# A change to a kernel

A Trainium2 kernel in Tile for eight cores. Each change is traced through the code before it is run; then its result is given, and at the end why.

## The inputs

From the reference program:

~~~python
kernel_name = 'mk_flamingo_gated_d1_seqx_r8_948102'
~~~

The reference program's inputs, by name, type and shape, before any split over the cores:

~~~text
x: bfloat16 [16, 256, 128]
ctx_1024: bfloat16 [16, 1601, 128]
g_xattn: bfloat16 [1]
g_ffn: bfloat16 [1]
L0_xattn_Wq: bfloat16 [16, 128, 8]
L0_xattn_Wk: bfloat16 [16, 128, 8]
L0_xattn_Wv: bfloat16 [16, 128, 8]
L0_xattn_Wo: bfloat16 [128, 128]
L0_ffn_router_w: bfloat16 [8, 128]
L0_ffn_w1: bfloat16 [8, 512, 128]
L0_ffn_b1: bfloat16 [8, 512]
L0_ffn_w2: bfloat16 [8, 128, 512]
L0_ffn_b2: bfloat16 [8, 128]
~~~

## The kernel

This version passes the check below.

~~~python
import concourse.bass as bass
import concourse.tile as tile
from concourse import mybir
from concourse.masks import make_identity
F32 = mybir.dt.float32
BF = mybir.dt.bfloat16
I32 = mybir.dt.int32
U32 = mybir.dt.uint32
A = mybir.AluOpType
AF = mybir.ActivationFunctionType
AX = mybir.AxisListType
M = 1601
MT = 12
LIMIT = 64.0
def input_shard_spec():
    c = ("core_a", "core_b", "hbm")
    return {"x": (c, None, None), "ctx_1024": (c, None, None)}
def kernel(tc, ins, outs):
    nc = tc.nc
    x, ctx, out = ins["x"], ins["ctx_1024"], outs[0]
    from contextlib import ExitStack
    with ExitStack() as es:
        P = es.enter_context(tc.sbuf_pool(name="const", bufs=1))
        W = es.enter_context(tc.sbuf_pool(name="work", bufs=2))
        PP = es.enter_context(tc.sbuf_pool(name="probs", bufs=5))
        PS = es.enter_context(tc.psum_pool(name="ps", bufs=2))
        PO = es.enter_context(tc.psum_pool(name="po", bufs=1))
        def S_tile(dt=F32):
            return PS.tile([128, 3, 512 if dt == F32 else 1024], dt, name="S", tag="S")
        def m_tile(dt=F32):
            return PO.tile([128, 512 if dt == F32 else 1024], dt, name="m", tag="m")
        xs = P.tile([128, 4, 128], BF, name="xs")
        wn = P.tile([48, 128, 8], BF, name="wn")
        cs = [P.tile([128, MT, 128], BF, name=f"cs{b}") for b in range(2)]
        ctl = [P.tile([65, 128], BF, name=f"ctl{b}") for b in range(2)]
        def ctx_view(b):
            return ctx[b, 0:1536, :].rearrange("(p t) d -> p t d", t=MT)
        xv = x.rearrange("b (p i) d -> p b i d", p=128)
        xsv = xs[:].rearrange("p (b i) d -> p b i d", b=2)
        nc.sync.dma_start(out=xsv, in_=xv)
        nc.scalar.dma_start(out=wn[0:16], in_=ins["L0_xattn_Wq"][:, :, :])
        nc.sync.dma_start(out=cs[0][:, 0:4, :], in_=ctx_view(0)[:, 0:4, :])
        nc.scalar.dma_start(out=wn[16:32], in_=ins["L0_xattn_Wk"][:, :, :])
        nc.scalar.dma_start(out=wn[32:48], in_=ins["L0_xattn_Wv"][:, :, :])
        nc.sync.dma_start(out=cs[0][:, 4:12, :], in_=ctx_view(0)[:, 4:12, :])
        nc.sync.dma_start(out=ctl[0][:], in_=ctx[0, 1536:1601, :])
        nc.sync.dma_start(out=cs[1][:], in_=ctx_view(1))
        nc.sync.dma_start(out=ctl[1][:], in_=ctx[1, 1536:1601, :])
        won = P.tile([128, 128], BF, name="won")
        nc.sync.dma_start(out=won[:], in_=ins["L0_xattn_Wo"][:, :])
        rwn = P.tile([8, 128], BF, name="rwn")
        nc.sync.dma_start(out=rwn[:], in_=ins["L0_ffn_router_w"][:, :])
        b1n = P.tile([32, 128], BF, name="b1n")
        nc.sync.dma_start(out=b1n[:], in_=ins["L0_ffn_b1"].rearrange("e (t p) -> (e t) p", p=128))
        b2n = P.tile([8, 128], BF, name="b2n")
        nc.sync.dma_start(out=b2n[:], in_=ins["L0_ffn_b2"][:, :])
        gg = P.tile([128, 2], BF, name="gg")
        nc.sync.dma_start(out=gg[:, 0:1], in_=ins["g_xattn"][None, :].to_broadcast((128, 1)))
        nc.sync.dma_start(out=gg[:, 1:2], in_=ins["g_ffn"][None, :].to_broadcast((128, 1)))
        w1n = P.tile([128, 32, 128], BF, name="w1n")
        nc.sync.dma_start(out=w1n[:], in_=ins["L0_ffn_w1"].rearrange("e (t p) c -> p (e t) c", p=128))
        w2n = P.tile([128, 8, 512], BF, name="w2n")
        nc.sync.dma_start(out=w2n[:], in_=ins["L0_ffn_w2"].rearrange("e c h -> c e h"))
        ident = P.tile([128, 128], BF, name="ident")
        make_identity(nc, ident[:])
        epsc = P.tile([128, 4], F32, name="epsc")
        nc.gpsimd.memset(epsc[:], -0.5)
        ec = P.tile([128, 8], F32, name="ec")
        nc.gpsimd.memset(ec[:], 2.718281828459045)
        m16 = P.tile([128, 16], BF, name="m16")
        nc.gpsimd.memset(m16[:], 1.0)
        nc.gpsimd.affine_select(m16[:], m16[:], compare_op=A.is_ge, fill=0.0, base=0, pattern=[[-8, 16]], channel_multiplier=1)
        nc.gpsimd.affine_select(m16[:], m16[:], compare_op=A.is_ge, fill=0.0, base=7, pattern=[[8, 16]], channel_multiplier=-1)
        m4 = P.tile([128, 4], BF, name="m4")
        with nc.allow_low_precision(reason="0/1 sums"):
            nc.vector.tensor_reduce(m4[:], m16[:].rearrange("p (r h) -> p h r", r=4), AX.X, A.add)
        im = P.tile([64, 16], BF, name="im")
        nc.gpsimd.tensor_copy(im[0:32, :], ident[0:32, 0:16])
        nc.gpsimd.tensor_copy(im[32:64, :], ident[32:64, 32:48])
        on16 = P.tile([16, 128], BF, name="on16")
        nc.gpsimd.memset(on16[:], 1.0)
        it8 = P.tile([128, 8], F32, name="it8")
        nc.gpsimd.iota(it8[:], pattern=[[1, 8]], base=0, channel_multiplier=0, allow_small_or_imprecise_dtypes=True)
        tg = P.tile([128, 2], F32, name="tg")
        VF = [P.tile([128, MT, 16, 9], BF, name=f"VF{b}") for b in range(2)]
        VA = [P.tile([128, 16, 9], BF, name=f"VA{b}") for b in range(2)]
        VB = [P.tile([128, 16, 9], BF, name=f"VB{b}") for b in range(2)]
        Vl = P.tile([64, 16, 9], BF, name="Vl")
        for b in range(2):
            nc.gpsimd.memset(VF[b][:, :, :, 8], 1.0)
            nc.gpsimd.memset(VA[b][:], 0.0)
            nc.gpsimd.memset(VB[b][:], 0.0)
            nc.gpsimd.memset(VA[b][0:64, :, 8], 1.0)
            nc.gpsimd.memset(VB[b][64:128, :, 8], 1.0)
        nc.gpsimd.tensor_copy(Vl[:, :, 8], im[:])
        kl = [P.tile([128, 32], BF, name=f"kl{b}") for b in range(2)]
        for b in range(2):
            nc.gpsimd.memset(kl[b][:], 0.0)
        wt = P.tile([128, 3, 16, 8], BF, name="wt")
        wps = m_tile(BF)
        for e in range(8):
            nc.tensor.transpose(wps[:, e * 48 : (e + 1) * 48], wn[:, :, e], ident[0:48, 0:48])
        for i in range(3):
            nc.vector.tensor_copy(
                wt[:, i], wps[:, 0:384].rearrange("p (e w h) -> p w h e", e=8, w=3)[:, i]
            )
        wq, wk, wv = (wt[:, i].rearrange("p h e -> p (h e)") for i in range(3))
        def layernorm(src, dst, n):
            st = W.tile([128, n, 6], F32, name="st", tag="st")
            mv = W.tile([128, n, 2], F32, name="mv", tag="mv")
            rs = W.tile([128, n], F32, name="rs", tag="rs")
            for i in range(n):
                nc.vector.bn_stats(st[:, i], src[:, i])
            for i in range(n):
                nc.vector.bn_aggr(mv[:, i], st[:, i])
            nc.gpsimd.tensor_scalar(rs[:], mv[:, :, 1], 1e-5, 0.0, A.add, A.add)
            nc.gpsimd.tensor_tensor(rs[:], rs[:], epsc[:, 0:n], A.pow)
            for i in range(n):
                nc.vector.tensor_scalar(dst[:, i], src[:, i], mv[:, i, 0:1], rs[:, i : i + 1], A.subtract, A.mult)
        xn = P.tile([128, 4, 128], BF, name="xn")
        xnT = P.tile([128, 512], BF, name="xnT")
        qT = P.tile([128, 512], BF, name="qT")
        qb = [P.tile([128, 4, 128], BF, name=f"qb{u}") for u in range(4)]
        def q_proj(b, mk):
            layernorm(xs[:, 2 * b : 2 * b + 2], xn[:, 2 * b : 2 * b + 2], 2)
            yield
            t = mk(BF)
            for i in range(2):
                nc.tensor.transpose(t[:, i * 128 : (i + 1) * 128], xn[:, 2 * b + i], ident[:])
            s = slice(256 * b, 256 * b + 256)
            nc.vector.tensor_copy(xnT[:, s], t[:, 0:256])
            yield
            t = mk(F32)
            nc.tensor.matmul(t[:, 0:256], lhsT=wq, rhs=xnT[:, s], start=True, stop=True)
            nc.vector.tensor_copy(qT[:, s], t[:, 0:256])
            yield
            for i in range(2):
                u = 2 * b + i
                nc.vector.tensor_tensor(
                    qb[u][:],
                    qT[:, u * 128 : (u + 1) * 128].unsqueeze(1).to_broadcast((128, 4, 128)),
                    m4[:].unsqueeze(2).to_broadcast((128, 4, 128)),
                    A.mult,
                )
                yield
        ctxT = [P.tile([128, M], BF, name=f"ctxT{b}") for b in range(2)]
        kT = [P.tile([128, M], BF, name=f"kT{b}") for b in range(2)]
        def kv_chunk(b, t0, n, mk, cp):
            t = mk(BF)
            s = slice(128 * t0, 128 * (t0 + n))
            for i in range(n):
                nc.tensor.transpose(t[:, i * 128 : (i + 1) * 128], cs[b][:, t0 + i], ident[:])
            cp(ctxT[b][:, s], t[:, 0 : 128 * n])
            yield
            t = mk(F32)
            nc.tensor.matmul(t[:, 0 : 128 * n], lhsT=wk, rhs=ctxT[b][:, s], start=True, stop=True)
            cp(kT[b][:, s], t[:, 0 : 128 * n])
            yield
            t = mk(F32)
            for i in range(n):
                nc.tensor.matmul(
                    t[:, i * 128 : (i + 1) * 128], lhsT=ctxT[b][:, 128 * (t0 + i) : 128 * (t0 + i + 1)], rhs=wv,
                    start=True, stop=True,
                )
            for i in range(0, n, 2):
                nc.vector.tensor_copy(
                    VF[b][:, t0 + i : t0 + i + 2, :, 0:8],
                    t[:, i * 128 : i * 128 + 256].rearrange("p (t h e) -> p t h e", t=2, h=16),
                )
            yield
        def kv_tail(b, mk):
            t = mk(BF)
            nc.tensor.transpose(t[:, 0:65], ctl[b][:], ident[0:65, 0:65])
            nc.vector.tensor_copy(ctxT[b][:, 1536:1601], t[:, 0:65])
            yield
            t = mk(F32)
            nc.tensor.matmul(t[:, 0:65], lhsT=wk, rhs=ctxT[b][:, 1536:1601], start=True, stop=True)
            nc.vector.tensor_copy(kT[b][:, 1536:1601], t[:, 0:65])
            nc.vector.tensor_tensor(
                kl[b][:, 0:16], m16[:], kT[b][:, 1600:1601].to_broadcast((128, 16)), A.mult
            )
            yield
            t = mk(F32)
            for o in (0, 64):
                nc.tensor.matmul(
                    t[o : o + 64, 0:128], lhsT=ctxT[b][:, 1536:1600], rhs=wv, start=True, stop=True
                )
            nc.vector.tensor_copy(VA[b][0:64, :, 0:8], t[0:64, 0:128].rearrange("p (h e) -> p h e", h=16))
            nc.vector.tensor_copy(VB[b][64:128, :, 0:8], t[64:128, 0:128].rearrange("p (h e) -> p h e", h=16))
            yield
            cr = W.tile([128, 32], BF, name="cr", tag="cr")
            nc.vector.tensor_copy(cr[:], ctxT[b][:, 1600:1601].to_broadcast((128, 32)))
            t = mk(F32)
            r = slice(32 * b, 32 * b + 32)
            nc.tensor.matmul(t[r, 0:128], lhsT=cr[:], rhs=wv, start=True, stop=True)
            nc.vector.tensor_tensor(
                Vl[r, :, 0:8],
                t[r, 0:128].rearrange("p (h e) -> p h e", h=16),
                im[r, :].unsqueeze(2).to_broadcast((32, 16, 8)),
                A.mult,
            )
            yield
        woT = P.tile([128, 128], BF, name="woT")
        rwT = P.tile([128, 8], BF, name="rwT")
        w1T = P.tile([128, 32, 128], BF, name="w1T")
        w2T = P.tile([128, 32, 128], BF, name="w2T")
        bd = P.tile([128, 32], F32, name="bd")
        def small_weights():
            nc.scalar.activation(tg[:], gg[:], AF.Tanh)
            t = m_tile(BF)
            nc.tensor.transpose(t[:, 0:128], won[:], ident[:])
            nc.tensor.transpose(t[:, 128:136], rwn[:], ident[0:8, 0:8])
            nc.tensor.transpose(t[:, 136:168], b1n[:], ident[0:32, 0:32])
            nc.vector.tensor_copy(woT[:], t[:, 0:128])
            nc.vector.tensor_copy(rwT[:], t[:, 128:136])
            nc.vector.tensor_copy(bd[:], t[:, 136:168])
            yield
        def ffn_weights():
            sw = P.tile([128, 32], F32, name="sw")
            for j in range(8):
                s = slice(4 * j, 4 * j + 4)
                nc.vector.tensor_reduce(sw[:, s], w1n[:, s], AX.X, A.add)
                nc.gpsimd.tensor_tensor(sw[:, s], bd[:, s], sw[:, s], A.subtract)
                nc.gpsimd.tensor_scalar(sw[:, s], sw[:, s], 1.0 / 128, 0.0, A.mult, A.add)
                nc.gpsimd.tensor_tensor(
                    w1n[:, s], w1n[:, s], sw[:, s].unsqueeze(2).to_broadcast((128, 4, 128)), A.add
                )
                t = m_tile(BF)
                for i in range(4):
                    nc.tensor.transpose(t[:, i * 128 : (i + 1) * 128], w2n[:, j, i * 128 : (i + 1) * 128], ident[:])
                nc.vector.tensor_copy(w2T[:, s], t[:, 0:512])
                yield
            for j in range(8):
                s = slice(4 * j, 4 * j + 4)
                t = m_tile(BF)
                for i in range(4):
                    nc.tensor.transpose(t[:, i * 128 : (i + 1) * 128], w1n[:, 4 * j + i], ident[:])
                nc.vector.tensor_copy(w1T[:, s], t[:, 0:512])
                yield
        flag = P.tile([1, 1], I32, name="flag")
        def bound():
            mx = P.tile([16, 10], F32, name="bmx")
            sq = P.tile([128, 512], BF, name="bsq")
            def one(src, n, col):
                nc.gpsimd.tensor_tensor(sq[:, 0:n], src, src, A.mult)
                t = m_tile(F32)
                nc.tensor.matmul(t[0:16, 0:n], lhsT=m16[:], rhs=sq[:, 0:n], start=True, stop=True)
                nc.vector.tensor_reduce(mx[:, col : col + 1], t[0:16, 0:n], AX.X, A.max)
            one(qT[:], 512, 0)
            yield
            for b in range(2):
                for c in range(4):
                    n = 512 if c < 3 else 65
                    one(kT[b][:, 512 * c : 512 * c + n], n, 1 + 4 * b + c)
                    yield
            km = P.tile([16, 2], F32, name="bkm")
            nc.vector.tensor_reduce(km[:, 0:1], mx[:, 1:9], AX.X, A.max)
            nc.vector.tensor_tensor(km[:, 1:2], km[:, 0:1], mx[:, 0:1], A.mult)
            ok = P.tile([16, 2], BF, name="bok")
            nc.vector.memset(ok[:, 1:2], 1.0)
            nc.vector.tensor_scalar(ok[:, 0:1], km[:, 1:2], (8.0 * LIMIT) ** 2, None, A.is_le)
            yield
            t = m_tile(F32)
            nc.tensor.matmul(t[0:1, 0:1], lhsT=ok[:, 0:1], rhs=ok[:, 1:2], start=True, stop=True)
            nc.vector.tensor_scalar(flag[:], t[0:1, 0:1], 16.0, None, A.is_lt)
            yield
        Osb = [P.tile([128, 16, 9], F32, name=f"Osb{u}") for u in range(4)]
        def bank_list():
            L = []
            for b in range(2):
                ua, ub = 2 * b, 2 * b + 1
                full = lambda u: [("f", u, kt, rg) for kt in range(MT) for rg in range(4)]
                tail = [("t", b, None, rg) for rg in range(4)]
                L += full(ua) + tail + full(ub)
            return L
        def attention(nm=None, bg=None):
            st = {}
            L = bank_list()
            groups = [L[i : i + 3] for i in range(0, len(L), 3)]
            left = {u: 12 * 4 + 5 for u in range(4)}
            p1 = P.tile([64, 256], BF, name="p1", tag="p1")
            tails = {}
            Sg = {}
            def scores(g):
                S = S_tile()
                Sg[g] = S
                for j, (k, u, kt, rg) in enumerate(groups[g]):
                    r = slice(32 * rg, 32 * rg + 32)
                    if k == "f":
                        parts = [(u, 0, 128, kT[u // 2][r, kt * 128 : (kt + 1) * 128])]
                    else:
                        parts = [(2 * u + i, 64 * i, 64, kT[u][r, 1536:1600]) for i in range(2)]
                    for uu, o, n, lhs in parts:
                        nc.tensor.matmul(
                            S[o : o + n, j, :], lhsT=lhs, rhs=qb[uu][r].rearrange("p h q -> p (h q)"),
                            start=True, stop=nm is None, skip_group_check=nm is not None,
                        )
                        if nm is not None:
                            nc.tensor.matmul(
                                S[o : o + n, j, :], lhsT=on16[:, 0:n],
                                rhs=nm[uu][0][:, 4 * rg : 4 * rg + 4].rearrange("p h q -> p (h q)"),
                                start=False, stop=True, skip_group_check=True,
                            )
            def leftover():
                t = m_tile(F32)
                for b in range(2):
                    r = slice(32 * b, 32 * b + 32)
                    nc.tensor.matmul(
                        t[r, 0:256], lhsT=kl[b][:], rhs=qT[:, 256 * b : 256 * b + 256],
                        start=True, stop=nm is None, skip_group_check=nm is not None,
                    )
                    if nm is not None:
                        for i in range(2):
                            nc.tensor.matmul(
                                t[r, 128 * i : 128 * i + 128], lhsT=ident[0:16, 0:32], rhs=nm[2 * b + i][1][:],
                                start=False, stop=True, skip_group_check=True,
                            )
                nc.scalar.activation(p1[:], t[0:64, 0:256], AF.Exp, scale=0.125)
            def pv(u, lhs, rhs, c0, c1):
                if u not in st:
                    st[u] = PO.tile([128, 144], F32, name="O", tag="O")
                    start = True
                else:
                    start = False
                nc.tensor.matmul(st[u][:, c0:c1], lhsT=lhs, rhs=rhs, start=start, stop=True, skip_group_check=True)
            def done(u, n=1):
                left[u] -= n
                if left[u] == 0:
                    nc.vector.tensor_copy(Osb[u][:].rearrange("p h e -> p (h e)"), st[u][:])
                    return True
                return False
            def pv_tail(u):
                b = u // 2
                VV = (VA, VB)[u % 2][b]
                for rg in range(4):
                    Pt, j = tails[(b, rg)]
                    for h in range(4):
                        hh = 4 * rg + h
                        pv(u, Pt[:, j, h * 128 : (h + 1) * 128], VV[:, hh, :], hh * 9, hh * 9 + 9)
                    done(u)
                r = slice(32 * b, 32 * b + 32)
                q0 = 128 * (u % 2)
                pv(u, p1[r, q0 : q0 + 128], Vl[r].rearrange("p h e -> p (h e)"), 0, 144)
                return done(u)
            scores(0)
            scores(1)
            for g in range(len(groups)):
                nb = len(groups[g])
                keep = any(k[0] == "t" for k in groups[g])
                if keep:
                    Pt = P.tile([128, 3, 512], BF, name=f"Pt{g}", tag=f"Pt{g}")
                else:
                    Pt = PP.tile([128, 3, 512], BF, name="Pt", tag="Pt")
                nc.scalar.activation(
                    Pt[:, 0:nb].rearrange("p a b -> p (a b)"), Sg[g][:, 0:nb].rearrange("p a b -> p (a b)"), AF.Exp, scale=0.125
                )
                del Sg[g]
                if g + 2 < len(groups):
                    scores(g + 2)
                if g == 12:
                    leftover()
                for j, (k, u, kt, rg) in enumerate(groups[g]):
                    if k == "t":
                        tails[(u, rg)] = (Pt, j)
                        if rg == 3:
                            if pv_tail(2 * u):
                                yield 2 * u
                        continue
                    if u % 2 == 1 and kt == 0 and rg == 0:
                        pv_tail(u)
                    for h in range(4):
                        hh = 4 * rg + h
                        pv(u, Pt[:, j, h * 128 : (h + 1) * 128], VF[u // 2][:, kt, hh, :], hh * 9, hh * 9 + 9)
                    if done(u):
                        yield u
                yield None
        x1 = P.tile([128, 4, 128], F32, name="x1")
        xn2 = P.tile([128, 4, 128], BF, name="xn2")
        xn2T = P.tile([128, 4, 128], BF, name="xn2T")
        xp1 = P.tile([128, 512], BF, name="xp1")
        cw = P.tile([128, 4, 8], F32, name="cw")
        def post(u):
            rl = W.tile([128, 16], F32, name="rl", tag="rl")
            o = W.tile([128, 16, 8], BF, name="o", tag="o")
            oT = W.tile([128, 128], BF, name="oT", tag="oT")
            nc.vector.reciprocal(rl[:], Osb[u][:, :, 8])
            nc.vector.tensor_tensor(o[:], Osb[u][:, :, 0:8], rl[:].unsqueeze(2).to_broadcast((128, 16, 8)), A.mult)
            yield
            t = m_tile(BF)
            nc.tensor.transpose(t[:, 0:128], o[:].rearrange("p h e -> p (h e)"), ident[:])
            nc.vector.tensor_copy(oT[:], t[:, 0:128])
            yield
            t = m_tile(F32)
            nc.tensor.matmul(t[:, 0:128], lhsT=oT[:], rhs=woT[:], start=True, stop=True)
            nc.vector.scalar_tensor_tensor(x1[:, u], t[:, 0:128], tg[:, 0:1], xs[:, u], A.mult, A.add)
            yield
            layernorm(x1[:, u : u + 1], xn2[:, u : u + 1], 1)
            yield
            t = m_tile(BF)
            nc.tensor.transpose(t[:, 0:128], xn2[:, u], ident[:])
            nc.vector.tensor_copy(xn2T[:, u], t[:, 0:128])
            nc.vector.tensor_scalar(xp1[:, 128 * u : 128 * u + 128], t[:, 0:128], 1.0, None, A.add)
            yield
            t = m_tile(F32)
            nc.tensor.matmul(t[:, 0:8], lhsT=xn2T[:, u], rhs=rwT[:], start=True, stop=True)
            lg = W.tile([128, 8], F32, name="lg", tag="lg")
            nc.vector.tensor_copy(lg[:], t[:, 0:8])
            yield
            v8 = W.tile([128, 8], F32, name="v8", tag="v8")
            i8 = W.tile([128, 8], U32, name="i8", tag="i8")
            if8 = W.tile([128, 2], F32, name="if8", tag="if8")
            nc.vector.max(v8[:], lg[:])
            nc.vector.max_index(i8[:], v8[:], lg[:])
            nc.vector.tensor_copy(if8[:], i8[:, 0:2])
            d8 = W.tile([128, 8], F32, name="d8", tag="d8")
            nc.vector.tensor_scalar(d8[:], v8[:], v8[:, 0:1], None, A.subtract)
            nc.gpsimd.tensor_tensor(d8[:], ec[:], d8[:], A.pow)
            yield
            z = W.tile([128, 4], F32, name="z", tag="z")
            nc.vector.tensor_reduce(z[:, 0:1], d8[:], AX.X, A.add)
            nc.vector.tensor_tensor(z[:, 1:2], d8[:, 0:1], d8[:, 1:2], A.add)
            nc.vector.scalar_tensor_tensor(z[:, 2:3], z[:, 0:1], 1e-8, z[:, 1:2], A.mult, A.add)
            nc.vector.reciprocal(z[:, 3:4], z[:, 2:3])
            c2 = W.tile([128, 2], F32, name="c2", tag="c2")
            nc.vector.tensor_scalar(c2[:], d8[:, 0:2], z[:, 3:4], tg[:, 1:2], A.mult, A.mult)
            yield
            oh = W.tile([128, 8], F32, name="oh", tag="oh")
            nc.vector.tensor_scalar(oh[:], it8[:], if8[:, 0:1], c2[:, 0:1], A.is_equal, A.mult)
            nc.vector.tensor_scalar(cw[:, u], it8[:], if8[:, 1:2], c2[:, 1:2], A.is_equal, A.mult)
            nc.vector.tensor_tensor(cw[:, u], cw[:, u], oh[:], A.add)
            cb = W.tile([128, 8], BF, name="cb", tag="cb")
            nc.vector.tensor_copy(cb[:], cw[:, u])
            yield
            t = m_tile(BF)
            nc.tensor.transpose(t[0:8, 0:128], cb[:], ident[:])
            cT = W.tile([8, 128], BF, name="cT", tag="cT")
            nc.vector.tensor_copy(cT[:], t[0:8, 0:128])
            yield
            t = m_tile(F32)
            nc.tensor.matmul(t[:, 0:128], lhsT=cT[:], rhs=b2n[:], start=True, stop=True)
            nc.vector.tensor_tensor(x1[:, u], x1[:, u], t[:, 0:128], A.add)
            yield
        ob = P.tile([128, 4, 128], BF, name="ob")
        acc = P.tile([128, 4, 128], F32, name="acc")
        def ffn(u0, n):
            N = 128 * n
            per = 3 // n
            xr = slice(128 * u0, 128 * (u0 + n))
            for e0 in range(0, 8, per):
                ex = list(range(e0, min(8, e0 + per)))
                S = S_tile()
                Sf = S[:].rearrange("p a b -> p (a b)")
                hT = W.tile([128, 1536], BF, name="hT", tag="hT")
                for j, e in enumerate(ex):
                    for t in range(4):
                        c = (4 * j + t) * N
                        while c < (4 * j + t + 1) * N:
                            c1 = min((4 * j + t + 1) * N, (c // 512 + 1) * 512)
                            o = c - (4 * j + t) * N
                            nc.tensor.matmul(
                                Sf[:, c:c1], lhsT=w1T[:, 4 * e + t], rhs=xp1[:, 128 * u0 + o : 128 * u0 + o + c1 - c],
                                start=True, stop=True, skip_group_check=True,
                            )
                            c = c1
                w = len(ex) * 4 * N
                nc.scalar.activation(hT[:, 0:w], Sf[:, 0:w], AF.Gelu_apprx_tanh)
                for j, e in enumerate(ex):
                    t = PO.tile([128, n, 128], F32, name="y", tag="m" if e % 2 else "O")
                    for i in range(n):
                        for k in range(4):
                            c = (4 * j + k) * N + 128 * i
                            nc.tensor.matmul(
                                t[:, i], lhsT=hT[:, c : c + 128], rhs=w2T[:, 4 * e + k], start=k == 0, stop=k == 3
                            )
                    for i in range(n):
                        u = u0 + i
                        src = x1[:, u] if e == 0 else acc[:, u]
                        dst = ob[:, u] if e == 7 else acc[:, u]
                        nc.vector.scalar_tensor_tensor(dst, t[:, i], cw[:, u, e : e + 1], src, A.mult, A.add)
        def row_max():
            nms = []
            for u in range(4):
                b = u // 2
                mx = P.tile([128, 16], F32, name="smx", tag="smx")
                part = P.tile([128, 4], F32, name="spt", tag="spt")
                for h in range(16):
                    rg, hq = h // 4, h % 4
                    r = slice(32 * rg, 32 * rg + 32)
                    for c in range(4):
                        n = 512 if c < 3 else 65
                        t = m_tile(F32)
                        nc.tensor.matmul(t[:, 0:n], lhsT=qb[u][r, hq], rhs=kT[b][r, 512 * c : 512 * c + n], start=True, stop=True)
                        nc.vector.tensor_reduce(part[:, c : c + 1], t[:, 0:n], AX.X, A.max)
                    nc.vector.tensor_reduce(mx[:, h : h + 1], part[:], AX.X, A.max)
                nb = P.tile([128, 16], BF, name="snb", tag="snb")
                nc.vector.tensor_scalar(nb[:], mx[:], -1.0, None, A.mult)
                t = m_tile(BF)
                nc.tensor.transpose(t[0:16, 0:128], nb[:], ident[:])
                nT = P.tile([16, 128], BF, name=f"snT{u}")
                nc.vector.tensor_copy(nT[:], t[0:16, 0:128])
                blk = P.tile([16, 16, 128], BF, name=f"sbk{u}")
                nc.vector.tensor_tensor(
                    blk[:], nT[:].unsqueeze(1).to_broadcast((16, 16, 128)),
                    ident[0:16, 0:16].unsqueeze(2).to_broadcast((16, 16, 128)), A.mult,
                )
                nms.append((blk, nT))
            return nms
        def run(gen):
            for _ in gen:
                pass
        def Sbank(dt):
            t = S_tile(dt)
            return t[:, 0]
        vcp = lambda o, i: nc.vector.tensor_copy(o, i)
        run(kv_chunk(0, 0, 4, Sbank, lambda o, i: nc.scalar.copy(o, i)))
        run(q_proj(0, m_tile))
        def halves(b, t0):
            return [kv_chunk(b, t, 2, m_tile, vcp) for t in range(t0, MT, 2)]
        early = halves(0, 4) + [kv_tail(0, m_tile), q_proj(1, m_tile)] + halves(1, 0) + [kv_tail(1, m_tile)]
        jobs = early + [small_weights(), bound(), ffn_weights()]
        def step():
            while jobs:
                if next(jobs[0], "end") != "end":
                    return
                jobs.pop(0)
        with tc.manual_schedule(engines={mybir.EngineType.PE, mybir.EngineType.Activation}):
            credit = 0.0
            for ev in attention():
                if ev is not None:
                    if ev < 3:
                        jobs.append(post(ev))
                    continue
                credit += 2.0 if jobs and jobs[0] in early else 1.5
                while credit >= 1:
                    step()
                    credit -= 1
            while jobs:
                step()
        v = nc.values_load(
            flag[0:1, 0:1], min_val=0, max_val=1,
            skip_runtime_bounds_check_because="the flag is 0 or 1 by construction",
        )
        with tc.If(v != 0):
            run(attention(row_max()))
            for u in range(3):
                run(post(u))
        every = P.tile([128, 8, 4, 128], BF, name="every")
        ov = out.rearrange("(r b) (p i) d -> p r b i d", r=8, p=128)
        evb = every[:].rearrange("p r (b i) d -> p r b i d", b=2)
        run(post(3))
        ffn(0, 3)
        ffn(3, 1)
        ring = dict(replica_groups=[list(range(8))], sems=1)
        for lo, hi in ((0, 3), (3, 4)):
            dst = every[:, :, lo:hi]
            with tc.collective(shared_outs=[dst], **ring) as cc:
                (recv,) = cc.sems
                cc.remote_dma_broadcast_einops(
                    dst, ob[:, lo:hi], remote_sem=recv, repeat="R p u f -> S p R u f"
                )
                cc.wait_inc(recv, 16, acquire=[dst])
            if lo == 0:
                nc.sync.dma_start(out=ov[:, :, 0], in_=evb[:, :, 0])
                nc.scalar.dma_start(out=ov[:, :, 1, 0], in_=evb[:, :, 1, 0])
            else:
                nc.sync.dma_start(out=ov[:, 0:4, 1, 1], in_=evb[:, 0:4, 1, 1])
                nc.scalar.dma_start(out=ov[:, 4:8, 1, 1], in_=evb[:, 4:8, 1, 1])
~~~

## The check

Each version is built for the chip and then run in the instruction-level simulator with its race detector on. The run must end, and the outputs must be finite and agree with the reference within bounds. A version can fail by a data race, a semaphore race, a deadlock, NaN or inf, wrong values, a read of memory that it has not written, or a refusal by the build. The simulator fills memory that was never written with NaN and refuses most reads of bytes that still belong to an earlier tile. Tile gives a tile its slot at its first write; tiles of one tag take their slots in the order in which the code first writes them, while other ready work may be reordered; a deadlock over slots is found when the kernel is built.

## Change 1, to the kernel above

~~~diff
--- before.py
+++ after.py
@@ -11,7 +11,7 @@
 AX = mybir.AxisListType
 M = 1601
 MT = 12
-LIMIT = 64.0
+LIMIT = 72.0
 def input_shard_spec():
     c = ("core_a", "core_b", "hbm")
     return {"x": (c, None, None), "ctx_1024": (c, None, None)}
@@ -37,12 +37,12 @@
             return ctx[b, 0:1536, :].rearrange("(p t) d -> p t d", t=MT)
         xv = x.rearrange("b (p i) d -> p b i d", p=128)
         xsv = xs[:].rearrange("p (b i) d -> p b i d", b=2)
-        nc.sync.dma_start(out=xsv, in_=xv)
-        nc.scalar.dma_start(out=wn[0:16], in_=ins["L0_xattn_Wq"][:, :, :])
-        nc.sync.dma_start(out=cs[0][:, 0:4, :], in_=ctx_view(0)[:, 0:4, :])
-        nc.scalar.dma_start(out=wn[16:32], in_=ins["L0_xattn_Wk"][:, :, :])
-        nc.scalar.dma_start(out=wn[32:48], in_=ins["L0_xattn_Wv"][:, :, :])
-        nc.sync.dma_start(out=cs[0][:, 4:12, :], in_=ctx_view(0)[:, 4:12, :])
+        nc.scalar.dma_start(out=xsv, in_=xv)
+        for i, n in enumerate(("Wk", "Wq", "Wv")):
+            nc.sync.dma_start(out=wn[16 * i : 16 * i + 16], in_=ins["L0_xattn_" + n][:, :, :])
+        nc.scalar.dma_start(out=cs[0][:, 0:4, :], in_=ctx_view(0)[:, 0:4, :])
+        nc.sync.dma_start(out=cs[0][:, 4:8, :], in_=ctx_view(0)[:, 4:8, :])
+        nc.sync.dma_start(out=cs[0][:, 8:12, :], in_=ctx_view(0)[:, 8:12, :])
         nc.sync.dma_start(out=ctl[0][:], in_=ctx[0, 1536:1601, :])
         nc.sync.dma_start(out=cs[1][:], in_=ctx_view(1))
         nc.sync.dma_start(out=ctl[1][:], in_=ctx[1, 1536:1601, :])
@@ -74,6 +74,8 @@
         m4 = P.tile([128, 4], BF, name="m4")
         with nc.allow_low_precision(reason="0/1 sums"):
             nc.vector.tensor_reduce(m4[:], m16[:].rearrange("p (r h) -> p h r", r=4), AX.X, A.add)
+        m4f = P.tile([128, 4], F32, name="m4f")
+        nc.vector.tensor_copy(m4f[:], m4[:])
         im = P.tile([64, 16], BF, name="im")
         nc.gpsimd.tensor_copy(im[0:32, :], ident[0:32, 0:16])
         nc.gpsimd.tensor_copy(im[32:64, :], ident[32:64, 32:48])
@@ -87,7 +89,6 @@
         VB = [P.tile([128, 16, 9], BF, name=f"VB{b}") for b in range(2)]
         Vl = P.tile([64, 16, 9], BF, name="Vl")
         for b in range(2):
-            nc.gpsimd.memset(VF[b][:, :, :, 8], 1.0)
             nc.gpsimd.memset(VA[b][:], 0.0)
             nc.gpsimd.memset(VB[b][:], 0.0)
             nc.gpsimd.memset(VA[b][0:64, :, 8], 1.0)
@@ -96,15 +97,18 @@
         kl = [P.tile([128, 32], BF, name=f"kl{b}") for b in range(2)]
         for b in range(2):
             nc.gpsimd.memset(kl[b][:], 0.0)
+        def late_constants():
+            for b in range(2):
+                nc.vector.memset(VF[b][:, :, :, 8], 1.0)
         wt = P.tile([128, 3, 16, 8], BF, name="wt")
-        wps = m_tile(BF)
+        wps = PO.tile([128, 1024], BF, name="wps", tag="O")
         for e in range(8):
             nc.tensor.transpose(wps[:, e * 48 : (e + 1) * 48], wn[:, :, e], ident[0:48, 0:48])
         for i in range(3):
             nc.vector.tensor_copy(
                 wt[:, i], wps[:, 0:384].rearrange("p (e w h) -> p w h e", e=8, w=3)[:, i]
             )
-        wq, wk, wv = (wt[:, i].rearrange("p h e -> p (h e)") for i in range(3))
+        wk, wq, wv = (wt[:, i].rearrange("p h e -> p (h e)") for i in range(3))
         def layernorm(src, dst, n):
             st = W.tile([128, n, 6], F32, name="st", tag="st")
             mv = W.tile([128, n, 2], F32, name="mv", tag="mv")
@@ -121,28 +125,30 @@
         xnT = P.tile([128, 512], BF, name="xnT")
         qT = P.tile([128, 512], BF, name="qT")
         qb = [P.tile([128, 4, 128], BF, name=f"qb{u}") for u in range(4)]
-        def q_proj(b, mk):
-            layernorm(xs[:, 2 * b : 2 * b + 2], xn[:, 2 * b : 2 * b + 2], 2)
-            yield
+        def q_proj(u, n, mk, both=False):
+            layernorm(xs[:, u : u + n], xn[:, u : u + n], n)
+            yield 3
             t = mk(BF)
-            for i in range(2):
-                nc.tensor.transpose(t[:, i * 128 : (i + 1) * 128], xn[:, 2 * b + i], ident[:])
-            s = slice(256 * b, 256 * b + 256)
-            nc.vector.tensor_copy(xnT[:, s], t[:, 0:256])
-            yield
+            for i in range(n):
+                nc.tensor.transpose(t[:, i * 128 : (i + 1) * 128], xn[:, u + i], ident[:])
+            s = slice(128 * u, 128 * (u + n))
+            nc.vector.tensor_copy(xnT[:, s], t[:, 0 : 128 * n])
+            yield 1
             t = mk(F32)
-            nc.tensor.matmul(t[:, 0:256], lhsT=wq, rhs=xnT[:, s], start=True, stop=True)
-            nc.vector.tensor_copy(qT[:, s], t[:, 0:256])
-            yield
-            for i in range(2):
-                u = 2 * b + i
+            nc.tensor.matmul(t[:, 0 : 128 * n], lhsT=wq, rhs=xnT[:, s], start=True, stop=True)
+            for i in range(n):
+                src = t[:, i * 128 : (i + 1) * 128]
+                k = 2 if both else 4
                 nc.vector.tensor_tensor(
-                    qb[u][:],
-                    qT[:, u * 128 : (u + 1) * 128].unsqueeze(1).to_broadcast((128, 4, 128)),
-                    m4[:].unsqueeze(2).to_broadcast((128, 4, 128)),
+                    qb[u + i][:, 0:k],
+                    src.unsqueeze(1).to_broadcast((128, k, 128)),
+                    m4[:, 0:k].unsqueeze(2).to_broadcast((128, k, 128)),
                     A.mult,
                 )
-                yield
+                for j in range(k, 4):
+                    nc.scalar.mul(qb[u + i][:, j], src, m4f[:, j : j + 1])
+            nc.vector.tensor_copy(qT[:, s], t[:, 0 : 128 * n])
+            yield 1
         ctxT = [P.tile([128, M], BF, name=f"ctxT{b}") for b in range(2)]
         kT = [P.tile([128, M], BF, name=f"kT{b}") for b in range(2)]
         def kv_chunk(b, t0, n, mk, cp):
@@ -162,11 +168,10 @@
                     t[:, i * 128 : (i + 1) * 128], lhsT=ctxT[b][:, 128 * (t0 + i) : 128 * (t0 + i + 1)], rhs=wv,
                     start=True, stop=True,
                 )
-            for i in range(0, n, 2):
-                nc.vector.tensor_copy(
-                    VF[b][:, t0 + i : t0 + i + 2, :, 0:8],
-                    t[:, i * 128 : i * 128 + 256].rearrange("p (t h e) -> p t h e", t=2, h=16),
-                )
+            nc.vector.tensor_copy(
+                VF[b][:, t0 : t0 + n, :, 0:8].rearrange("p t h e -> p (t h) e"),
+                t[:, 0 : n * 128].rearrange("p (g e) -> p g e", e=8),
+            )
             yield
         def kv_tail(b, mk):
             t = mk(BF)
@@ -250,8 +255,8 @@
             yield
             for b in range(2):
                 for c in range(4):
-                    n = 512 if c < 3 else 65
-                    one(kT[b][:, 512 * c : 512 * c + n], n, 1 + 4 * b + c)
+                    n = 400 if c < 3 else 401
+                    one(kT[b][:, 400 * c : 400 * c + n], n, 1 + 4 * b + c)
                     yield
             km = P.tile([16, 2], F32, name="bkm")
             nc.vector.tensor_reduce(km[:, 0:1], mx[:, 1:9], AX.X, A.max)
@@ -385,27 +390,25 @@
             oT = W.tile([128, 128], BF, name="oT", tag="oT")
             nc.vector.reciprocal(rl[:], Osb[u][:, :, 8])
             nc.vector.tensor_tensor(o[:], Osb[u][:, :, 0:8], rl[:].unsqueeze(2).to_broadcast((128, 16, 8)), A.mult)
-            yield
+            yield 1
             t = m_tile(BF)
             nc.tensor.transpose(t[:, 0:128], o[:].rearrange("p h e -> p (h e)"), ident[:])
             nc.vector.tensor_copy(oT[:], t[:, 0:128])
-            yield
+            yield 1
             t = m_tile(F32)
             nc.tensor.matmul(t[:, 0:128], lhsT=oT[:], rhs=woT[:], start=True, stop=True)
             nc.vector.scalar_tensor_tensor(x1[:, u], t[:, 0:128], tg[:, 0:1], xs[:, u], A.mult, A.add)
-            yield
             layernorm(x1[:, u : u + 1], xn2[:, u : u + 1], 1)
-            yield
+            yield 3
             t = m_tile(BF)
             nc.tensor.transpose(t[:, 0:128], xn2[:, u], ident[:])
             nc.vector.tensor_copy(xn2T[:, u], t[:, 0:128])
             nc.vector.tensor_scalar(xp1[:, 128 * u : 128 * u + 128], t[:, 0:128], 1.0, None, A.add)
-            yield
+            yield 1
             t = m_tile(F32)
             nc.tensor.matmul(t[:, 0:8], lhsT=xn2T[:, u], rhs=rwT[:], start=True, stop=True)
             lg = W.tile([128, 8], F32, name="lg", tag="lg")
             nc.vector.tensor_copy(lg[:], t[:, 0:8])
-            yield
             v8 = W.tile([128, 8], F32, name="v8", tag="v8")
             i8 = W.tile([128, 8], U32, name="i8", tag="i8")
             if8 = W.tile([128, 2], F32, name="if8", tag="if8")
@@ -415,7 +418,6 @@
             d8 = W.tile([128, 8], F32, name="d8", tag="d8")
             nc.vector.tensor_scalar(d8[:], v8[:], v8[:, 0:1], None, A.subtract)
             nc.gpsimd.tensor_tensor(d8[:], ec[:], d8[:], A.pow)
-            yield
             z = W.tile([128, 4], F32, name="z", tag="z")
             nc.vector.tensor_reduce(z[:, 0:1], d8[:], AX.X, A.add)
             nc.vector.tensor_tensor(z[:, 1:2], d8[:, 0:1], d8[:, 1:2], A.add)
@@ -423,23 +425,22 @@
             nc.vector.reciprocal(z[:, 3:4], z[:, 2:3])
             c2 = W.tile([128, 2], F32, name="c2", tag="c2")
             nc.vector.tensor_scalar(c2[:], d8[:, 0:2], z[:, 3:4], tg[:, 1:2], A.mult, A.mult)
-            yield
             oh = W.tile([128, 8], F32, name="oh", tag="oh")
             nc.vector.tensor_scalar(oh[:], it8[:], if8[:, 0:1], c2[:, 0:1], A.is_equal, A.mult)
             nc.vector.tensor_scalar(cw[:, u], it8[:], if8[:, 1:2], c2[:, 1:2], A.is_equal, A.mult)
             nc.vector.tensor_tensor(cw[:, u], cw[:, u], oh[:], A.add)
             cb = W.tile([128, 8], BF, name="cb", tag="cb")
             nc.vector.tensor_copy(cb[:], cw[:, u])
-            yield
+            yield 5
             t = m_tile(BF)
             nc.tensor.transpose(t[0:8, 0:128], cb[:], ident[:])
             cT = W.tile([8, 128], BF, name="cT", tag="cT")
             nc.vector.tensor_copy(cT[:], t[0:8, 0:128])
-            yield
+            yield 1
             t = m_tile(F32)
             nc.tensor.matmul(t[:, 0:128], lhsT=cT[:], rhs=b2n[:], start=True, stop=True)
             nc.vector.tensor_tensor(x1[:, u], x1[:, u], t[:, 0:128], A.add)
-            yield
+            yield 1
         ob = P.tile([128, 4, 128], BF, name="ob")
         acc = P.tile([128, 4, 128], F32, name="acc")
         def ffn(u0, n):
@@ -512,30 +513,46 @@
             t = S_tile(dt)
             return t[:, 0]
         vcp = lambda o, i: nc.vector.tensor_copy(o, i)
-        run(kv_chunk(0, 0, 4, Sbank, lambda o, i: nc.scalar.copy(o, i)))
-        run(q_proj(0, m_tile))
-        def halves(b, t0):
-            return [kv_chunk(b, t, 2, m_tile, vcp) for t in range(t0, MT, 2)]
-        early = halves(0, 4) + [kv_tail(0, m_tile), q_proj(1, m_tile)] + halves(1, 0) + [kv_tail(1, m_tile)]
-        jobs = early + [small_weights(), bound(), ffn_weights()]
-        def step():
-            while jobs:
-                if next(jobs[0], "end") != "end":
+        acp = lambda o, i: nc.scalar.copy(o, i)
+        c0, c1 = kv_chunk(0, 0, 4, Sbank, acp), kv_chunk(0, 4, 4, Sbank, acp)
+        next(c0)
+        next(c0)
+        run(q_proj(0, 1, m_tile, both=True))
+        next(c1)
+        next(c1)
+        late_constants()
+        next(c0)
+        early = [c1, kv_chunk(0, 8, 4, m_tile, vcp), q_proj(1, 1, m_tile), kv_tail(0, m_tile), q_proj(2, 2, m_tile)]
+        early += [kv_chunk(1, t, 3, m_tile, vcp) for t in range(0, MT, 3)] + [kv_tail(1, m_tile)]
+        low = early + [small_weights(), bound(), ffn_weights()]
+        high = []
+        def step(g):
+            for job in high:
+                if job[1] <= g:
+                    k = next(job[0], "end")
+                    if k == "end":
+                        high.remove(job)
+                        continue
+                    job[1] = g + (k or 1)
                     return
-                jobs.pop(0)
+            while low:
+                if next(low[0], "end") != "end":
+                    return
+                low.pop(0)
         with tc.manual_schedule(engines={mybir.EngineType.PE, mybir.EngineType.Activation}):
-            credit = 0.0
+            g = 0
             for ev in attention():
                 if ev is not None:
                     if ev < 3:
-                        jobs.append(post(ev))
+                        p = post(ev)
+                        high.append([p, g + next(p)])
                     continue
-                credit += 2.0 if jobs and jobs[0] in early else 1.5
-                while credit >= 1:
-                    step()
-                    credit -= 1
-            while jobs:
-                step()
+                step(g)
+                g += 1
+            print("left", len(low), len(high))
+            while low or high:
+                step(g)
+                g += 1
         v = nc.values_load(
             flag[0:1, 0:1], min_val=0, max_val=1,
             skip_runtime_bounds_check_because="the flag is 0 or 1 by construction",
~~~

### Trace

1. The diff, hunk by hunk.
- `LIMIT` goes from 64 to 72; it feeds only the `is_le` bound.
- The loads of `xs`, `wn` and `cs[0]` move between the sync and scalar queues. `wn` now holds Wk, Wq, Wv at partitions 0, 16 and 32.
- A new F32 tile `m4f` [128,4] is copied from `m4`.
- The memset of the VF ones column moves to `late_constants` on VectorE.
- `wps` moves from tag "m" to tag "O". The unpack becomes `wk, wq, wv`.
- `q_proj(u, n, mk, both)` builds `qb` straight from PSUM, partly by `scalar.mul`, then writes `qT`.
- `kv_chunk` copies VF in one instruction.
- `bound` uses pieces of 400 and 401.
- `post` yields numbers and has fewer yields.
- The scheduling is new: two chunks are started early, and lists `low` and `high` take one step per attention group.

2. Weights. Does the new partition order meet the right names? The transpose gives columns `(e w h)`, w=0 from partitions 0..15, which is Wk; w=1 is Wq and w=2 is Wv. The unpack `wk, wq, wv = wt[:,0..2]` matches. All 48 partitions are written before the transposes read them. This closes.

3. PSUM. S takes 3 banks times 2 bufs, which is 6; "m" is 1 and "O" is 1, so 8 in all. `wps` is 1024 BF16, 2048 bytes, exactly one bank. Its last read is the third `wt` copy, and st[0] is first written later under tag "O", so the slot is free by then. No cycle appears.

4. The `q_proj` operands. `tensor_tensor` takes `src` from PSUM and `m4` from SBUF, so only one tensor input lies in PSUM, as the Trainium skill's PSUM page requires. `scalar.mul(..., m4f[:, j:j+1])` has a [128,1] F32 per-partition scale, written by the VectorE copy well before. With `both`, columns 0..1 come from VectorE and 2..3 from ScalarE; otherwise k=4 and the inner loop is empty. All four heads are filled.

5. VF. `"p t h e -> p (t h) e"`: the t step is 16*9=144 and the h step is 9, so 16*9 equals 144 and the two merge. The source has 128n columns in groups of 8, that is 16n groups. For n=3 this is 48 groups on both sides. The ones column is written for all 12 tiles before attention begins.

6. `bound`: 3 pieces of 400 and one of 401 from offset 1200 end at 1601. Eight columns 1..8 are filled. Both fit one bank. Closed.

7. The schedule, run by hand. Before attention, `c0` has advanced three times, `c1` twice, and `q_proj(0,1)` is complete: `kT[0]` tiles 0..7, VF tiles 0..3, `qb[0]`, and `qT[:,0:128]`. Then one `step(g)` follows each group, since `yield None` comes once per group. A finished generator is popped inside the same step, so no step is wasted.
- g=0: `c1` third part, VF tiles 4..7.
- g=1,2,3: chunk (0,8): ctxT, kT, VF tiles 8..11.
- g=4,5,6: `q_proj(1,1)`; `qT[:,128:256]` and `qb[1]` appear at g=6.
- g=7..10: `kv_tail(0)`; `kl[0]` at g=8, VA/VB at g=9, Vl rows 0..31 at g=10.
- g=11: `q_proj(2,2)` layernorm.
- g=12: its transposes and the `xnT` copy.
- g=13: its matmul, `qb[2]`, `qb[3]` and `qT[:,256:512]`.
- g=14 on: the chunks of batch 1.

8. Do the full scores and PVs of batch 0 follow their producers? Tile kt=8 is item 32, group 10, with scores emitted at g=8; kT 8..11 are from g=2 and VF from g=3. Items 48..51 are the tails, groups 16 and 17, with scores emitted at g=14 and 15; they need `qb[1]` (g=6) and the kT tail (g=8). These close.

9. Does `leftover()` follow its producers? It is called `if g == 12:`, in the body of group 12 and before that group's `yield None`. Steps issued by then are g=0..11, twelve in all. It loops `for b in range(2)` with `rhs=qT[:, 256 * b : 256 * b + 256]`. For b=0, columns 0..255 are written. For b=1, it reads columns 256..511, whose only writer is `nc.vector.tensor_copy(qT[:, s], ...)` in `q_proj(2, 2)`, at step 13. That writer comes after the read in program order, so Tile records a write after a read and keeps the read first.

10. Could anything else supply those bytes? `qT` has no memset, and `high` is empty until unit 0 is done at g=17, so the count is not disturbed. In the old code two steps ran per group: 24 by g=11, with `q_proj(1)` finished at step 21 (12 + 4 + 5), so the columns were there. `kl[1]`, still zero from its memset in both versions, does not mask the read: zero times NaN is NaN. The bytes of `qT[:,256:512]` are unwritten at that point.

11. What follows from it: `t[32:64, 0:256]` and so `p1[32:64]` would carry the fill; `pv_tail(2)` and `pv_tail(3)` would add it to all 144 columns of batch 1.

12. The rest, briefly. Batch 1's first group is 33 (item 100), scores emitted at g=31; `q_proj(2,2)` ended at g=13 and chunk (1,0) at g=16. `post(0)` takes six steps from g=18, which moves the last chunk of batch 1 to about g=31, while its tile 9 is item 136, group 45. `kv_tail(1)` is then still ahead of group 49. Removing a finished entry from `high` while iterating only skips a neighbour for one step.

13. Weighing: the deciding place is the `leftover` matmul for b=1 at group 12, which reads `qT[:,256:512]` one trip before the producer is even issued, on every schedule. The first symptom forecast is a read of never-written SBUF; NaN on the way is the same fault's next appearance.

Verdict before the run: it reads memory that it has not written, or goes out of bounds (chance of passing: 4 in 100).

### Result

The version read memory that it had not written, or went out of bounds.

~~~text
concourse.bass_interp.WorkerFailure: Worker process crashed during simulation: 1 (exit code 1), 2 (exit code 1), 3 (exit code 1), 4 (exit code 1), 5 (exit code 1), 6 (exit code 1), 7 (exit code 1), 8 (exit code 1)
Worker 1 raised RuntimeError: Attempt to read data for sbuf tensor qT_200 (id: 41) accessed memory that's uninitialized
(The other workers' errors are in this exception's `raised`, and on stderr.)
~~~

## Trying a fix

Step 9 found this fault: `qT_200` is the `qT` whose columns 256..511 `leftover()` reads at group 12, before step 13 writes them. Two reads share the slip: `kl[1]` there, still zero, and `woT`, `tg`, `rwT` in `post(0)` from step 19, before `small_weights()`.

~~~diff
--- before.py
+++ after.py
@@ -307,19 +307,18 @@
                                 start=False, stop=True, skip_group_check=True,
                             )
-            def leftover():
+            def leftover(b):
                 t = m_tile(F32)
-                for b in range(2):
-                    r = slice(32 * b, 32 * b + 32)
-                    nc.tensor.matmul(
-                        t[r, 0:256], lhsT=kl[b][:], rhs=qT[:, 256 * b : 256 * b + 256],
-                        start=True, stop=nm is None, skip_group_check=nm is not None,
-                    )
-                    if nm is not None:
-                        for i in range(2):
-                            nc.tensor.matmul(
-                                t[r, 128 * i : 128 * i + 128], lhsT=ident[0:16, 0:32], rhs=nm[2 * b + i][1][:],
-                                start=False, stop=True, skip_group_check=True,
-                            )
-                nc.scalar.activation(p1[:], t[0:64, 0:256], AF.Exp, scale=0.125)
+                r = slice(32 * b, 32 * b + 32)
+                nc.tensor.matmul(
+                    t[r, 0:256], lhsT=kl[b][:], rhs=qT[:, 256 * b : 256 * b + 256],
+                    start=True, stop=nm is None, skip_group_check=nm is not None,
+                )
+                if nm is not None:
+                    for i in range(2):
+                        nc.tensor.matmul(
+                            t[r, 128 * i : 128 * i + 128], lhsT=ident[0:16, 0:32], rhs=nm[2 * b + i][1][:],
+                            start=False, stop=True, skip_group_check=True,
+                        )
+                nc.scalar.activation(p1[r], t[r, 0:256], AF.Exp, scale=0.125)
             def pv(u, lhs, rhs, c0, c1):
                 if u not in st:
@@ -363,6 +362,6 @@
                 if g + 2 < len(groups):
                     scores(g + 2)
-                if g == 12:
-                    leftover()
+                if g in (12, 48):
+                    leftover(g // 48)
                 for j, (k, u, kt, rg) in enumerate(groups[g]):
                     if k == "t":
@@ -524,6 +523,7 @@
         next(c0)
         early = [c1, kv_chunk(0, 8, 4, m_tile, vcp), q_proj(1, 1, m_tile), kv_tail(0, m_tile), q_proj(2, 2, m_tile)]
+        early += [small_weights()]
         early += [kv_chunk(1, t, 3, m_tile, vcp) for t in range(0, MT, 3)] + [kv_tail(1, m_tile)]
-        low = early + [small_weights(), bound(), ffn_weights()]
+        low = early + [bound(), ffn_weights()]
         high = []
         def step(g):
~~~

Batch 0's leftover runs at group 12 with its inputs ready. Batch 1's runs at 48, after `kl[1]` at step 36 and before `pv_tail(2)` at group 50. `small_weights()` takes step 14, ahead of `post(0)` at 19, and moves the last batch 1 chunk to 32, still before group 45. The space total is unchanged. The remaining risk is a slot wait on tag "m" or an unseen fault behind the first; neither appears in the count. Chance of passing: 86 in 100.

The patched version passed the check.

The pass confirms the three hunks together, not on a chip. No run tested the `small_weights()` hunk or the later `kl[1]` read alone. The patch cures the fault and adds no needless order. It gives up the single `leftover()` activation over both batches, and batch 1's chunks start one step later. Moving `q_proj(2, 2, m_tile)` earlier would feed `qT`, but not `kl[1]`. The zero `kl[1]` at group 12 predates the change; its memset had written it.

## Why change 1 failed

Tile takes dependencies from the accesses in the order in which the code writes them, so a producer issued after its reader cannot feed it; this comes from the code and the check. Before the change, the faster steps wrote `qT` in time, and the one queue kept `post(0)` behind `small_weights()`. On a chip (not run), zero `kl[1]` cancels finite residue, but NaN or inf residue spreads. The unwritten `woT` reads, at g=19 for unit 0 and at g=35 for unit 1, would corrupt those units.

The trace in hindsight. The forecast was right, and step 9 decided it. Recounted: 12 + 4 + 5 = 21 in the old code; in the failing version the last batch 1 chunk ends at g=31 and `kv_tail(1)` at g=37.

Step 12 left a gap: it placed `post(0)` from g=18 without asking who wrote what it reads. At g=19 it uses `woT` and `tg`, and `post(1)` does so at g=35, while `small_weights()` is reached only at g=40. That is a second unwritten read, later than the reported one, found by counting and shown by no run. In the patched version `small_weights()` runs at g=14.

Step 10 noted zero `kl[1]` without its effect on the value: in the original, p1 for batch 1 was exp(0)=1 in place of the exponential of key 1600's scaled score. The patched version computes that exponential, because `kl[1]` is written at g=36, before group 48.

To carry over. When background jobs are reordered, slowed or given a priority queue, recount at which group each producer is issued and compare it with every fixed-group reader such as `g == 12` and every job that can now overtake it.
